# A change to a kernel

A Trainium2 kernel in raw Bass. Each change is traced through the code before it is run; then its result is given, and at the end why.

## The inputs

The reference program's inputs, by name, type and shape:

~~~text
x: float32 [8, 256, 256]
cond_64: float32 [8, 64]
fside_16xSxS_0: float32 [16, 256, 256]
mask_BxS_bk0: bool [8, 256]
L0_cond_wt: float32 [8, 256]
L0_cond_wg: float32 [8, 64]
L0_cond_w_gate: float32 [8, 256, 128]
L0_cond_w_up: float32 [8, 256, 128]
L0_cond_w_down: float32 [8, 128, 256]
L0_cond_sw_gate: float32 [256, 256]
L0_cond_sw_up: float32 [256, 256]
L0_cond_sw_down: float32 [256, 256]
L0_ffn_Wg: float32 [256, 8]
L0_ffn_bg: float32 [8]
L0_ffn_W1: float32 [8, 256, 512]
L0_ffn_b1: float32 [8, 512]
L0_ffn_W2: float32 [8, 512, 256]
L0_ffn_b2: float32 [8, 256]
L1_cond_g_in: float32 [256]
L1_cond_null_attn_bias: float32 [16]
L1_cond_Wq: float32 [256, 1024]
L1_cond_Wkv: float32 [256, 128]
L1_cond_Wo: float32 [1024, 256]
L1_cond_g_out: float32 [256]
L1_ffn_gate_w: float32 [16, 256]
L1_ffn_expert_bias: float32 [16]
L1_ffn_w1: float32 [16, 128, 256]
L1_ffn_b1: float32 [16, 128]
L1_ffn_w2: float32 [16, 256, 128]
L1_ffn_b2: float32 [16, 256]
L1_ffn_w3: float32 [16, 128, 256]
L1_ffn_b3: float32 [16, 128]
L1_ffn_sw1: float32 [256, 256]
L1_ffn_sb1: float32 [256]
L1_ffn_sw2: float32 [256, 256]
L1_ffn_sb2: float32 [256]
L1_ffn_sw3: float32 [256, 256]
L1_ffn_sb3: float32 [256]
~~~

## The kernel

This version passes the check below. Parts that the changes do not touch are left out, as marked.

~~~python
from contextlib import ExitStack
import concourse.bass as bass
from concourse import mybir
F32 = mybir.dt.float32
F16 = mybir.dt.float16
I32 = mybir.dt.int32
U32 = mybir.dt.uint32
U8 = mybir.dt.uint8
ALU = mybir.AluOpType
ACT = mybir.ActivationFunctionType
AX_X = mybir.AxisListType.X
P = 128
BATCH, SEQ, DIM = 8, 256, 256
TOKENS = BATCH * SEQ
TT = TOKENS // P
KD = DIM // P
PAIRS = 2 * TOKENS
RING = 4
ROWS = 8
AHEAD = 8
AHEAD_EARLY = 2
BY_GPSIMD = 5
HEADS, DH = 16, 64
QT = SEQ // P
KEYS0, KEYS1 = 1 + P, 1 + SEQ
KEYS = KEYS0 + KEYS1
LN_EPS = 1e-5
HIDDEN_KEY = 1e30
LOWEST = -3e38
NPAIR = HEADS // 2
QUAD = 4
CHUNKS = 2
def slot_tiles(experts):
    return (PAIRS - experts) // P + experts
def live(s0, off, n):
    return not isinstance(s0, int) or 0 <= s0 + off < n
def wait(eng, sem, value):
    if not isinstance(value, int) or value > 0:
        eng.wait_ge(sem, value)
def steps(eng, n, body, lead, lag, first=RING, by=RING):
    lo = max(first, -(-lag // by) * by)
    hi = lo + (n - lead - lo) // by * by
    for s in range(0, lo):
        body(s - s % by, s % by)
    with eng.Fori(lo // by, hi // by) as i:
        for u in range(by):
            body(i * by, u)
    for s in range(hi, n + lag):
        body(s - s % by, s % by)
def one(ap, i):
    return ap[:, bass.ds(i, 1), :].rearrange("p o n -> p (o n)")
class Ring:
    def __init__(self, sem, name, depth=RING):
        self.sems = [sem(f"{name}{r}") for r in range(depth)]
        self.count = [0] * depth
class Use:
    def __init__(self, ring, tiles, dmas=1):
        self.sems, self.dmas = ring.sems, dmas
        self.before = list(ring.count)
        depth = len(ring.sems)
        for r in range(depth):
            ring.count[r] += 16 * dmas * len(range(r, tiles, depth))
        self.after = list(ring.count)
# ... lines 64 to 78 left out
        self.combined = sem(f"{name}_combined")
        self.combine_step = sem(f"{name}_combine_step")
# ... lines 81 to 95 left out
    def __init__(self, sem, name, kept, xT, hT, parts, w_in, w_out, b_in):
        self.xT, self.hT, self.parts, self.w_in, self.w_out, self.b_in = xT, hT, parts, w_in, w_out, b_in
        self.kept = kept
        self.n_parts = parts.shape[2]
        self.h_mm = sem(f"{name}_h_mm")
        self.part_ready = sem(f"{name}_part_ready")
        self.h_leaky = sem(f"{name}_h_leaky") if b_in is None else None
        self.h_ready = sem(f"{name}_h_ready")
        self.y_mm = sem(f"{name}_y_mm")
        self.y_out = sem(f"{name}_y_out")
# ... lines 106 to 121 left out
        self.xn_ready = sem("c_xn_ready")
# ... lines 123 to 125 left out
        self.kT_ready = sem("c_kT_ready")
# ... lines 127 to 144 left out
        self.weighted = sem("c_weighted")
def build(nc, io):
    ctx = ExitStack()
    with ctx:
        def sb(name, shape, dt=F32):
            return ctx.enter_context(nc.sbuf_tensor(name, shape, dt))
        def sem(name):
            return ctx.enter_context(nc.semaphore(name))
        def carve(region, sizes):
            at, parts = 0, []
            for n in sizes:
                parts.append(region[:, at:at + n])
                at += n
            return parts
        x2 = sb("x2", [P, TT, DIM])
# ... lines 160 to 206 left out
        (c_xn, c_xnT, c_qT, c_kT, c_v, c_bm, c_sc, c_p, c_pT, c_oT, c_mp, c_small, c_gat) = carve(
            work, [512, 512, 512, 2 * KEYS1, 128, 2 * KEYS, 2 * KEYS, 2 * KEYS, 768, 2048, KEYS, 32, 1024])
        c_gat = c_gat.rearrange("p (r c n) -> p r c n", r=QT, c=2)
# ... lines 210 to 228 left out
        gates = sb("gates", [P, 2, TT])
# ... lines 230 to 266 left out
        psX = ctx.enter_context(nc.psum_tensor("psX", [P, 512], F32))
        psH = ctx.enter_context(nc.psum_tensor("psH", [P, 2, 512], F32))
        psHT = ctx.enter_context(nc.psum_tensor("psHT", [P, 2, 512], F32))
        psY = ctx.enter_context(nc.psum_tensor("psY", [P, 512], F32))
        psL = ctx.enter_context(nc.psum_tensor("psL", [P, 512], F32))
        psM = ctx.enter_context(nc.psum_tensor("psM", [P, 512], F32))
# ... lines 273 to 279 left out
        y0_dram = nc.dram_tensor("y0_scratch", [TOKENS, DIM], F32, kind="Internal").ap()
        z_dram = nc.dram_tensor("z_scratch", [TOKENS, DIM], F32, kind="Internal").ap()
        def by_tile(dram):
            return dram.rearrange("(t p) d -> t p d", p=P)
        def dram_tile(dram, t):
            return by_tile(dram)[bass.ds(t, 1), :, :].rearrange("o p d -> (o p) d")
# ... lines 286 to 289 left out
        def done_dmas(use, s0, off):
            each, depth = 16 * use.dmas, len(use.sems)
            return (each // depth) * s0 + each * (off // depth + 1) + use.before[off % depth]
        def wait_dma(eng, use, s0, off):
            eng.wait_ge(use.sems[off % RING], done_dmas(use, s0, off))
        def wait_slot_free(eng, use, s0, off):
            wait(eng, use.sems[off % RING], done_dmas(use, s0, off) - 16 * use.dmas)
        def wait_dmas(eng, use):
            for r in range(RING):
                eng.wait_ge(use.sems[r], use.after[r])
# ... lines 300 to 303 left out
        def is_ahead(s0, off):
            return isinstance(s0, int) and ROWS <= s0 + off < ROWS + AHEAD
        def slot_rows(s0, off):
            if is_ahead(s0, off):
                return xs_ahead[:, s0 + off - ROWS, :]
            r = off % ROWS
            return xs[:, r, :] if r < RING else xr[:, r - RING, :]
        def rows_landed(f, s0, off):
            if is_ahead(s0, off):
                pair = (s0 + off - ROWS) // 2
                return f.ahead.sems[pair], f.ahead.after[pair]
            skipped = 0 if isinstance(s0, int) and s0 + off < ROWS else AHEAD // ROWS
            return f.loaded.sems[off % ROWS], done_dmas(f.loaded, s0, off) - 16 * skipped
        def stage(name, experts, src, loads, eps):
            s = Stage(sem, name, experts, src, 16 * loads, eps)
            s.pair_dram = nc.dram_tensor(f"{name}_pairs", [PAIRS + s.NT * P, DIM], F32, kind="Internal").ap()
            s.slots_stored = Use(slots_stored, s.NT)
            s.gathered = Use(gathered, TT) if name != "b" else None
            s.token_stored = Use(tokens_stored, TT) if name == "b" else None
            return s
        def ffn(name, n, hw, hk, kind, st, w_in, w_out, b_in, b_out):
            f = Ffn(sem, name, n, hw, hk, kind, st, w_in, w_out, b_in, b_out)
            f.loaded = Use(rows_gathered, n - AHEAD)
            f.ahead = Use(rows_ahead, AHEAD // 2, dmas=2)
            f.h_read = f.h_ready if kind == "leaky" else f.h_pre
            return f
        A = stage("a", 8, io["x"], 4, 1e-20)
        B = stage("b", 8, y0_dram, 4, 1e-9)
        D = stage("d", 16, z_dram, 7, 1e-10)
# ... lines 333 to 342 left out
        def shared(name, kept, xT, hT, parts, n, w_in, w_out, b_in):
            return Shared(sem, name, kept, xT.rearrange("p (k t) -> p k t", k=KD),
                          hT.rearrange("p (r c t) -> p r c t", r=2, c=CHUNKS), parts.rearrange("p (r n t) -> p r n t", r=2, n=n),
                          w_in, w_out, b_in)
        A.shared = shared("as", A.tokT_ready, a_xT, a_hT, a_parts, 3, a_sgu, a_sdown, None)
        B.shared = None
        D.shared = shared("ds", D.tokT_ready, d_xT, d_hT, d_parts, 2, d_s13, d_s2, d_sb13)
        B.token_ready, D.token_ready = A.combined, sem("d_token_ready")
        A.ffn, B.ffn, D.ffn = fA, fB, fD
        class Experts:
            def __init__(self, eng, f):
                self.eng, self.f = eng, f
                self.registers = [eng.alloc_register(f"{f.name}_expert{r}") for r in range(RING)]
            def fetch(self, s0, o):
                if live(s0, o, self.f.n):
                    self.eng.reg_load(self.registers[o % RING], tile_expert[0:1, bass.ds(s0 + o, 1)])
            def of(self, o):
                return self.eng.snap(self.registers[o % RING], min_val=0, max_val=self.f.st.E - 1)
# ... lines 361 to 385 left out
        def pe_counts(pe, st):
            n = TT * st.E
            pe.wait_ge(st.onehot_ready, 1)
            oh_et = oh16[:, 0:n].rearrange("p (t e) -> p e t", e=st.E)
            pe.matmul(psM[:, 0:n], before16[:, :], oh_et, start=True, stop=True)
            pe.matmul(psM[:, 256:256 + n], ones16[:, :], oh_et, start=True, stop=True).then_inc(st.prefix_done, 1)
        def pe_invert(pe, st):
            eq = eq_tile[:, 0:2 * TT * st.NT].rearrange("p (k a) -> p k a", a=st.NT)
            for k in range(2 * TT):
                if k % QUAD == 0:
                    pe.wait_ge(st.eqrow_ready, k // QUAD + 1)
                c = k // TT
                last = pe.matmul(psL[:, 64 * c:64 * c + st.NT], eq_row[:, k, :], eq[:, k, :], start=(k % TT == 0), stop=(k % TT == TT - 1))
            last.then_inc(st.inv_done, 1)
# ... lines 400 to 412 left out
        def pe_shared_out(pe, sh, q):
            pe.wait_ge(sh.h_ready, CHUNKS * (q + 1))
            for i in range(QUAD):
                t = QUAD * q + i
                wait(pe, sh.y_out, t - 1)
                for c in range(CHUNKS):
                    last = pe.matmul(shared_y[t % 2], sh.hT[:, q % 2, c, i * P:(i + 1) * P], sh.w_out[:, c, :],
                                     start=(c == 0), stop=(c == CHUNKS - 1))
                last.then_inc(sh.y_mm, 1)
# ... lines 422 to 437 left out
        def act_shared(act, sh, kind):
            for i, q in ((0, None), (1, None), (2, 0), (3, None), (4, 1), (5, None), (6, None), (7, 2), (None, 3)):
                if i is not None and not (kind == "leaky" and i >= BY_GPSIMD):
                    act_shared_in(act, sh, i, kind)
                if q is not None:
                    for t in range(QUAD * q, QUAD * q + QUAD):
                        act.wait_ge(sh.y_mm, t + 1)
                        nc.scalar.copy(acc[:, t, :], shared_y[t % 2]).then_inc(sh.y_out, 1)
        def act_shared_in(act, sh, i, kind):
# ... lines 447 to 450 left out
            if i >= BY_GPSIMD:
                nc.scalar.activation(parts[:, 0, :], gate, ACT.Silu, bias=sh.b_in[:, c:c + 1]).then_inc(sh.part_ready, 1)
            elif kind == "leaky":
                nc.scalar.activation(parts[:, 0, :], gate, ACT.Relu).then_inc(sh.part_ready, 1)
                nc.scalar.activation(parts[:, 2, :], gate, ACT.Relu, scale=-0.01).then_inc(sh.part_ready, 1)
                nc.scalar.copy(parts[:, 1, :], up).then_inc(sh.part_ready, 1)
            else:
                nc.scalar.activation(parts[:, 0, :], gate, ACT.Silu, bias=sh.b_in[:, c:c + 1]).then_inc(sh.part_ready, 1)
                nc.scalar.activation(parts[:, 1, :], up, ACT.Identity, bias=sh.b_in[:, CHUNKS + c:CHUNKS + c + 1]
                                     ).then_inc(sh.part_ready, 1)
        def pool_shared_in(pool, sh, i, kind):
            q, c = i // CHUNKS, i % CHUNKS
            parts = sh.parts[:, c, :, :]
            pool.wait_ge(sh.part_ready, sh.n_parts * (i + 1))
            if kind == "leaky":
                pool.tensor_tensor(parts[:, 0, :], parts[:, 0, :], parts[:, 2, :], ALU.subtract).then_inc(sh.h_leaky, 1)
                pool.wait_ge(sh.h_leaky, i + 1)
            wait(pool, sh.y_mm, QUAD * (q - 1))
            pool.tensor_tensor(sh.hT[:, q % 2, c, :], parts[:, 0, :], parts[:, 1, :], ALU.mult).then_inc(sh.h_ready, 1)
        def pool_shared_and_gather(pool, st, kind):
            sh = st.shared
            for i in range(BY_GPSIMD):
                pool_shared_in(pool, sh, i, kind)
            pool_gather_rows(pool, st, 0, ROWS + AHEAD)
        def dve_shared(dve, sh, kind):
            for i in range(BY_GPSIMD, CHUNKS * TT // QUAD):
# ... lines 477 to 480 left out
                if kind == "leaky":
                    dve.wait_ge(sh.h_mm, i + 1)
                    nc.vector.tensor_scalar(act_gate, gate, 0.01, None, ALU.mult).then_inc(sh.h_leaky, 1)
                    dve.wait_ge(sh.h_leaky, BY_GPSIMD + 2 * (i - BY_GPSIMD) + 1)
                    nc.vector.tensor_tensor(act_gate, act_gate, gate, ALU.max).then_inc(sh.h_leaky, 1)
                    dve.wait_ge(sh.h_leaky, BY_GPSIMD + 2 * (i - BY_GPSIMD) + 2)
                    nc.vector.tensor_tensor(hidden, act_gate, up, ALU.mult).then_inc(sh.h_ready, 1)
                else:
                    dve.wait_ge(sh.part_ready, sh.n_parts * BY_GPSIMD + i - BY_GPSIMD + 1)
                    nc.vector.scalar_tensor_tensor(out=hidden, in0=up, scalar=sh.b_in[:, CHUNKS + c:CHUNKS + c + 1], in1=act_gate,
                                                   op0=ALU.add, op1=ALU.mult).then_inc(sh.h_ready, 1)
        def pe_ffn(pe, f):
            experts = Experts(pe, f)
# ... lines 494 to 533 left out
        def load_broadcast(eng, dst, name, s):
            ap = dst.rearrange("p a n -> p (a n)") if dst.ndim == 3 else dst
            eng.dma_start(ap, io[name].to_broadcast([P, io[name].shape[1]])).then_inc(s, 16)
        def act_router(act, st):
            def body(s0, u):
                t = s0 + u
                act.wait_ge(st.tok_turned, t + 1)
                if not st.shared:
                    wait(act, st.logits_done, t - 1)
                dst = st.shared.xT[:, :, bass.ds(t * P, P)] if st.shared else xrT[:, u % 2, :, :]
                nc.scalar.copy(dst, router_x[u % 2]).then_inc(st.tokT_ready, 1)
            steps(act, TT, body, 0, 0)
        def act_ffn(act, f):
            def copy_x(s0, o):
                t, h = s0 + o, o % 2
                act.wait_ge(f.turned, t + 1)
                wait(act, f.h_mm, t - 1)
                nc.scalar.copy(xT[:, h, :, :], ffn_x[h]).then_inc(f.xT_ready, 1)
# ... lines 552 to 615 left out
        def dve_route(dve, st):
            E, NT, n = st.E, st.NT, TT * st.E
            count = [0]
            def done(ins):
                count[0] += 1
                ins.then_inc(st.route_step, 1)
                dve.wait_ge(st.route_step, count[0])
            def te(ap):
                return ap[:, 0:n].rearrange("p (t e) -> p t e", e=E)
            def et(ap):
                return ap[:, 0:n].rearrange("p (e t) -> p e t", e=E)
            def as_te(ap):
                return ap[:, 0:n].rearrange("p (e t) -> p t e", e=E)
            def per_token(ap):
                return ap.unsqueeze(2).to_broadcast([P, TT, E])
# ... lines 631 to 665 left out
            dve.wait_ge(st.prefix_done, 1)
            dve.wait_ge(st.exp_done if st is D else st.exp_wanted, 1)
            within, total = et(psM[:, 0:256]), et(psM[:, 256:512])
            incl = rt_lg[:, 0:n]
# ... lines 670 to 697 left out
            for k in range(0, 2 * TT, QUAD):
                v.tensor_tensor(eq_row[:, k:k + QUAD, :], row_f[:, k:k + QUAD].unsqueeze(2).to_broadcast([P, QUAD, P]),
                                iota_p16[:, :].unsqueeze(1).to_broadcast([P, QUAD, P]), ALU.is_equal).then_inc(st.eqrow_ready, 1)
            dve.wait_ge(st.inv_done, 1)
            done(v.tensor_copy(inv_c[:, :, 0:NT], psL[:, 0:128].rearrange("p (c a) -> p c a", c=2)[:, :, 0:NT]))
# ... lines 703 to 733 left out
            done(v.tensor_tensor(gates[:, 0, :], w1, den, ALU.mult))
            v.tensor_tensor(gates[:, 1, :], w2, den, ALU.mult).then_inc(st.routed, 1)
            dve.wait_ge(st.routed, 4)
        def act_route(act, st):
            n = TT * st.E
            act.wait_ge(st.exp_wanted, 1)
            act_f, scale = {"a": (ACT.Exp, 0.5), "b": (ACT.Exp, 0.2), "d": (ACT.Sigmoid, 1.0)}[st.name]
            src = rt_lg if st is D else rt_sc
            nc.scalar.activation(rt_sc[:, 0:n], src[:, 0:n], act_f, scale=scale).then_inc(st.exp_done, 1)
        def pool_gather_rows(pool, st, first, last):
            f = st.ffn
            if first == 0:
# ... lines 746 to 748 left out
                elif st is D:
                    pool.wait_ge(C.z_stored, 16 * TT)
            for t in range(first, last):
                if t == ROWS + AHEAD_EARLY:
                    pool.wait_ge(st.routed, 4)
                elif t >= ROWS + AHEAD:
                    before = t - ROWS if t >= 2 * ROWS + AHEAD else t - ROWS - AHEAD
                    pool.wait_ge(f.turned, before + 1)
                landed, _ = rows_landed(f, 0, t)
                pool.indirect_dma_start(out=slot_rows(0, t), out_offset=None, in_=st.src,
                                        in_offset=bass.IndirectOffsetOnAxis(ap=inv[:, t:t + 1], axis=0)).then_inc(landed, 16)
        def pool_scatter_rows(pool, st, t):
            if t == 0:
                pool.wait_ge(st.routed, 3)
            pool.wait_ge(st.ffn.y_out, t + 1)
            pool.indirect_dma_start(out=st.pair_dram, out_offset=bass.IndirectOffsetOnAxis(ap=home[:, t:t + 1], axis=0),
                                    in_=ys[:, t % RING, :], in_offset=None).then_inc(st.slots_stored.sems[t % RING], 16)
        def pool_slots(pool, st, between=None):
            sent, behind = 0, ROWS + 4
            for t in range(ROWS + AHEAD, st.NT + behind):
                upto = t - behind if t >= 2 * ROWS + AHEAD else t - ROWS - AHEAD - 3
                for done in range(sent, upto + 1):
                    pool_scatter_rows(pool, st, done)
                sent = max(sent, upto + 1)
                if t < st.NT:
                    pool_gather_rows(pool, st, t, t + 1)
                if between is not None:
                    between(pool, t)
        def pair_rows(st, t):
            pairs = st.pair_dram[0:PAIRS, :].rearrange("(c t p) d -> t p c d", c=2, p=P)
            return pairs[bass.ds(t, 1), :, :, :].rearrange("o p c d -> (o p) c d")
        def sp_combine(sp, st, store):
            def load(s0, u):
                sp.dma_start(gat[:, u, :, :], pair_rows(st, s0 + u)).then_inc(st.gathered.sems[u], 16)
            wait_dmas(sp, st.slots_stored)
            for u in range(RING):
                load(0, u)
            def body(s0, u):
                sp.wait_ge(st.combined, s0 + u + 1)
                store(s0, u)
                if live(s0, u + RING, TT):
                    load(s0 + RING, u)
            steps(sp, TT, body, RING, 0)
        C = Attention(sem, 16 * 6)
        def pe_q(pe, pair, j, b):
            if j == 0:
                pe.wait_ge(C.xnT_ready, 2 * b + 2)
            wait(pe, C.qT_ready, pair)
            for k in range(KD):
                last = pe.matmul(psY[:, 0:SEQ], c_wq[:, k, j * P:(j + 1) * P], c_xnT[:, k, :],
                                 start=(k == 0), stop=(k == KD - 1))
            last.then_inc(C.q_mm, 1)
        def pe_scores(pe, g, h, b, odd):
            pe.wait_ge(C.qT_ready, 8 * b + h // 2 + 1)
            if h == 0:
                pe.wait_ge(C.kT_ready, 2 * b + 2)
            wait(pe, C.score_ready, g - 1)
            q = c_qT[:, (h // 2) % 2, :]
            pe.matmul(psH[:, h % 2, 0:KEYS0], q[:, 0:P], c_kT[odd][:, h % 2, 0:KEYS0], start=True, stop=True)
            pe.matmul(psH[:, h % 2, KEYS0:KEYS], q[:, P:2 * P], c_kT[odd][:, h % 2, :], start=True, stop=True
                      ).then_inc(C.s_mm, 1)
        def pe_turn(pe, g, h, b):
            pe.wait_ge(C.pn_ready, g + 1)
            wait(pe, C.pT_ready[h % 2], 8 * b + h // 2)
            for n, at in enumerate((1, KEYS0 + 1, KEYS0 + 1 + P)):
                last = pe.transpose(psHT[:, h % 2, n * P:(n + 1) * P], c_p[:, h % 2, at:at + P], ident[:, :])
            last.then_inc(C.p_turned, 1)
        def pe_sum(pe, pair, j, b):
            for s in C.pT_ready:
                pe.wait_ge(s, pair + 1)
            if j == 0:
                pe.wait_ge(C.v_ready, b + 1)
            wait(pe, C.o_ready, pair)
            for n, keys, queries in ((0, 0, slice(0, SEQ)), (1, 1, slice(P, SEQ))):
                at = slice(n * SEQ, n * SEQ + queries.stop - queries.start)
                for o in range(2):
                    last = pe.matmul(psL[DH * o:DH * o + DH, queries], c_v[:, keys, :], c_pT[:, o, at],
                                     start=(n == 0), stop=(n == 1))
            last.then_inc(C.pv_mm, 1)
        def pe_out(pe, b):
            pe.wait_ge(C.o_ready, 8 * b + 8)
            wait(pe, C.z_step, 2 * b)
            for i in range(QT):
                for j in range(NPAIR):
                    last = pe.matmul(psM[:, i * DIM:(i + 1) * DIM], c_oT[:, j, i * P:(i + 1) * P], c_wo[:, j, :],
                                     start=(j == 0), stop=(j == NPAIR - 1))
            last.then_inc(C.wo_mm, 1)
        def pe_rows(pe, b):
            pe.wait_ge(C.xn_ready, 2 * b + 2)
            wait(pe, C.v_ready, b)
            for i in range(QT):
                for k in range(KD):
                    last = pe.transpose(rows_x[:, k, i, :], c_xn[:, i, k * P:(k + 1) * P], ident[:, :])
            last.then_inc(C.xn_turned, 1)
        def pe_kv(pe, b):
            pe.wait_ge(C.xnT_ready, 2 * b + 2)
            for k in range(KD):
                pe.matmul(keys_x, c_wkk[:, k, :], c_xnT[:, k, :],
                          start=(k == 0), stop=(k == KD - 1))
            for i in range(QT):
                for k in range(KD):
                    last = pe.matmul(values_x[:, i, :], c_xnT[:, k, i * P:(i + 1) * P], c_wvv[:, k, :],
                                     start=(k == 0), stop=(k == KD - 1))
            last.then_inc(C.kv_mm, 1)
        def pe_batch(pe, b, odd, first, last):
            for h in range(HEADS):
                g = 16 * b + h
                if not (last and h >= 14):
                    pe_scores(pe, g + 2, (h + 2) % HEADS, b + (h + 2) // HEADS, (odd + (h + 2) // HEADS) % 2)
                if h % 2 == 0 and not (last and h >= 12):
                    j = (h + 4) // 2
                    pe_q(pe, 8 * b + j, j % NPAIR, b + j // NPAIR)
                if h == 2 and not first:
                    pe_out(pe, b - 1)
                if h % 2 == 1 and h > 1:
                    pe_sum(pe, 8 * b + h // 2 - 1, h // 2 - 1, b)
                elif h == 1 and not first:
                    pe_sum(pe, 8 * b - 1, NPAIR - 1, b - 1)
                if h == 10 and not last:
                    pe_rows(pe, b + 1)
                if h == 11 and not last:
                    pe_kv(pe, b + 1)
                pe_turn(pe, g, h, b)
        def batches(eng, batch):
            batch(eng, 0, 0, True, False)
            with eng.Fori(0, (BATCH - 2) // 2) as i:
                for u in (1, 2):
                    batch(eng, 2 * i + u, u % 2, False, False)
            batch(eng, BATCH - 1, 1, False, True)
        def pe_attention(pe):
            pe.wait_ge(C.kT_fixed, 8)
            pe_rows(pe, 0)
            pe_kv(pe, 0)
            pe_q(pe, 0, 0, 0)
            pe_q(pe, 1, 1, 0)
            pe_scores(pe, 0, 0, 0, 0)
            pe_scores(pe, 1, 1, 0, 0)
            batches(pe, pe_batch)
            pe_sum(pe, NPAIR * BATCH - 1, NPAIR - 1, BATCH - 1)
            pe_out(pe, BATCH - 1)
        def act_rowsT(act, b):
            act.wait_ge(C.xn_turned, b + 1)
            wait(act, C.q_mm, 8 * b)
            wait(act, C.kv_mm, b)
            for k in range(KD):
                nc.scalar.activation(c_xnT[:, k, :], rows_x[:, k, :, :].rearrange("p i n -> p (i n)"), ACT.Identity,
                                     scale=g_in[:, k:k + 1]).then_inc(C.xnT_ready, 1)
        def act_mask(act, b):
            wait(act, C.bm_ready, 16 * b)
            m = mask8[:, bass.ds(b, 1), :].rearrange("p o n -> p (o n)")
            for dst, src in ((c_mp[:, 1:KEYS0], m[:, 0:P]), (c_mp[:, KEYS0 + 1:KEYS], m)):
                nc.scalar.activation(dst, src, ACT.Copy, scale=-HIDDEN_KEY, bias=HIDDEN_KEY).then_inc(C.mask_ready, 1)
        def act_q(act, pair, j):
            act.wait_ge(C.q_mm, pair + 1)
            wait(act, C.s_mm, 2 * pair - 2)
            nc.scalar.mul(c_qT[:, j % 2, :], psY[:, 0:SEQ], -(float(DH) ** -0.5)).then_inc(C.qT_ready, 1)
        def act_exp(act, g, h):
            act.wait_ge(C.score_ready, g + 1)
            wait(act, C.p_turned, g - 1)
            for i, (a, z) in enumerate(((0, KEYS0), (KEYS0, KEYS))):
                nc.scalar.activation(c_p[:, h % 2, a:z], c_sc[:, h % 2, a:z], ACT.Exp, scale=-1.0,
                                     bias=c_min[:, h % 2, i:i + 1], accum_out=c_sum[:, h % 2, i:i + 1]
                                     ).then_inc(C.p_ready, 1)
        def act_pT(act, g, h, b):
            act.wait_ge(C.p_turned, g + 1)
            wait(act, C.pv_mm, 8 * b + h // 2)
            nc.scalar.copy(c_pT[:, 0, :], psHT[:, 0, 0:3 * P]).then_inc(C.pT_ready[0], 1)
        def act_o(act, pair, j, b):
            act.wait_ge(C.pv_mm, pair + 1)
            if j == 0:
                wait(act, C.wo_mm, b)
            nc.scalar.activation(c_oT[:, j, :], psL[:, 0:SEQ], ACT.Identity, bias=nv2[:, 0:1]).then_inc(C.o_ready, 1)
        def act_batch(act, b, odd, first, last):
            for h in range(HEADS):
                g = 16 * b + h
                if h % 2 == 1:
                    act_pT(act, g - 1, h - 1, b)
                if not (last and h >= 14):
                    act_exp(act, g + 2, (h + 2) % HEADS)
                if h % 2 == 0 and not (last and h >= 12):
                    j = (h + 4) // 2
                    act_q(act, 8 * b + j, j % NPAIR)
                if h == 10 and not last:
                    act_rowsT(act, b + 1)
                if h == 13 and not last:
                    act_mask(act, b + 1)
                if h % 2 == 1 and h > 1:
                    act_o(act, 8 * b + h // 2 - 1, h // 2 - 1, b)
                elif h == 1 and not first:
                    act_o(act, 8 * b - 1, NPAIR - 1, b - 1)
        def act_attention(act):
            act_rowsT(act, 0)
            act_mask(act, 0)
            act_q(act, 0, 0)
            act_q(act, 1, 1)
            act_exp(act, 0, 0)
            act_exp(act, 1, 1)
            batches(act, act_batch)
            act_o(act, 8 * BATCH - 1, NPAIR - 1, BATCH - 1)
        def dve_first(dve, b):
            dve.wait_ge(C.pairs_loaded, 32 * b + 32)
            for i in range(QT):
                row = one(x2[:, :, :], 2 * b + i)
                nc.vector.scalar_tensor_tensor(out=row, in0=c_gat[:, i, 0, :], scalar=gates[:, 0, bass.ds(2 * b + i, 1)], in1=row,
                                               op0=ALU.mult, op1=ALU.add).then_inc(B.combine_step, 1)
        def dve_second(dve, b):
            dve.wait_ge(B.combine_step, 2 * b + 2)
            for i in range(QT):
                row = one(x2[:, :, :], 2 * b + i)
                nc.vector.scalar_tensor_tensor(out=row, in0=c_gat[:, i, 1, :], scalar=gates[:, 1, bass.ds(2 * b + i, 1)], in1=row,
                                               op0=ALU.mult, op1=ALU.add).then_inc(B.combined, 1)
        def dve_row_stats(dve, b):
            for i in range(QT):
                nc.vector.bn_stats(in_stats[:, i, :], one(x2[:, :, :], 2 * b + i)).then_inc(C.stat, 1)
        def dve_row_moments(dve, b):
            for i in range(QT):
                nc.vector.bn_aggr(in_mv[:, i, :], in_stats[:, i, :]).then_inc(C.mom_done, 1)
        def dve_row_variances(dve, b):
            dve.wait_ge(C.mom_done, 2 * b + 2)
            nc.vector.tensor_scalar(in_rstd[:, :], in_mv[:, :, 1:2].rearrange("p i o -> p (i o)"), LN_EPS, None, ALU.add
                                    ).then_inc(C.var_done, 1)
        def dve_rows(dve, b):
            dve.wait_ge(C.rstd_done, b + 1)
            wait(dve, C.xn_turned, b)
            for i in range(QT):
                nc.vector.tensor_scalar(c_xn[:, i, :], one(x2[:, :, :], 2 * b + i), in_mv[:, i, 0:1], in_rstd[:, i:i + 1],
                                        ALU.subtract, ALU.mult).then_inc(C.xn_ready, 1)
        def dve_k(dve, b, odd):
            dve.wait_ge(C.kv_mm, b + 1)
            wait(dve, C.s_mm, 16 * b - 16)
            for o in range(2):
                half = slice(DH * o, DH * o + DH)
                nc.vector.tensor_copy(c_kT[odd][half, o, 1:KEYS1], keys_x[half, :]
                                      ).then_inc(C.kT_ready, 1)
        def dve_v(dve, b):
            dve.wait_ge(C.kv_mm, b + 1)
            wait(dve, C.pv_mm, 8 * b)
            nc.vector.tensor_tensor(c_v, values_x[:, :, 0:DH], nvb[:, :].unsqueeze(1).to_broadcast([P, QT, DH]), ALU.subtract
                                    ).then_inc(C.v_ready, 1)
        def dve_scores(dve, g, h):
            for i, (a, z) in enumerate(((0, KEYS0), (KEYS0, KEYS))):
                last = nc.vector.tensor_tensor_reduce(c_sc[:, h % 2, a:z], psH[:, h % 2, a:z], c_bm[:, h % 2, a:z], 1.0, -LOWEST,
                                                      ALU.add, ALU.min, c_min[:, h % 2, i:i + 1])
            last.then_inc(C.score_ready, 1)
        def dve_scores_wait(dve, g):
            dve.wait_ge(C.s_mm, g + 1)
            dve.wait_ge(C.bm_ready, g + 1)
        def dve_sums(dve, g, h):
            dve.wait_ge(C.p_ready, 2 * g + 2)
            nc.vector.reciprocal(c_rec[:, h % 2, :], c_sum[:, h % 2, :]).then_inc(C.rec_ready, 1)
        def dve_norm(dve, g, h):
            dve.wait_ge(C.rec_ready, g + 1)
            nc.vector.tensor_scalar(c_p[:, h % 2, 1:KEYS0], c_p[:, h % 2, 1:KEYS0], c_rec[:, h % 2, 0:1], None, ALU.mult)
            own = c_p[:, h % 2, KEYS0 + 1:KEYS]
            nc.vector.tensor_scalar(own, own, c_rec[:, h % 2, 1:2], None, ALU.mult).then_inc(C.pn_ready, 1)
        def dve_pT(dve, g, h, b):
            dve.wait_ge(C.p_turned, g + 1)
            wait(dve, C.pv_mm, 8 * b + h // 2)
            nc.vector.tensor_copy(c_pT[:, 1, :], psHT[:, 1, 0:3 * P]).then_inc(C.pT_ready[1], 1)
        def dve_out_stats(dve):
            for i in range(QT):
                nc.vector.bn_stats(out_stats[:, i, :], psM[:, i * DIM:(i + 1) * DIM]).then_inc(C.ao_stat, 1)
        def dve_out_moments(dve):
            for i in range(QT):
                nc.vector.bn_aggr(out_mv[:, i, :], out_stats[:, i, :]).then_inc(C.out_mom, 1)
        def dve_out_variances(dve, b):
            dve.wait_ge(C.out_mom, 2 * b + 2)
            nc.vector.tensor_scalar(out_rstd[:, :], out_mv[:, :, 1:2].rearrange("p i o -> p (i o)"), LN_EPS, None, ALU.add
                                    ).then_inc(C.out_var, 1)
        def dve_out(dve, b):
            dve.wait_ge(C.out_rstd, b + 1)
            for i in range(QT):
                nc.vector.tensor_scalar(one(acc[:, :, :], 2 * b + i), psM[:, i * DIM:(i + 1) * DIM], out_mv[:, i, 0:1],
                                        out_rstd[:, i:i + 1], ALU.subtract, ALU.mult).then_inc(C.z_step, 1)
        def dve_batch(dve, b, odd, first, last):
            for h in range(HEADS):
                g = 16 * b + h
                if h == 9 and not last:
                    dve_rows(dve, b + 1)
                if h == 4 and not first:
                    dve.wait_ge(C.wo_mm, b)
                if h == 5 and not first:
                    dve.wait_ge(C.ao_stat, 2 * b)
                if h == 5 and not last:
                    dve.wait_ge(B.combined, 2 * b + 4)
                if h == 6 and not last:
                    dve.wait_ge(C.stat, 2 * b + 4)
                if not (last and h >= 14):
                    dve_scores_wait(dve, g + 2)
                if not (last and h >= 15):
                    dve_sums(dve, g + 1, (h + 1) % HEADS)
                if not (last and h >= 14):
                    dve_scores(dve, g + 2, (h + 2) % HEADS)
                if h == 13 and not last:
                    dve_k(dve, b + 1, 1 - odd)
                if h == 4 and not first:
                    dve_out_stats(dve)
                if h == 5 and not first:
                    dve_out_moments(dve)
                if h == 5 and not last:
                    dve_row_stats(dve, b + 1)
                if h == 6 and not last:
                    dve_row_moments(dve, b + 1)
                if h % 2 == 1:
                    dve_pT(dve, g, h, b)
                if not (last and h >= 15):
                    dve_norm(dve, g + 1, (h + 1) % HEADS)
                if h == 1 and not first:
                    dve_v(dve, b)
                if h == 5 and not first:
                    dve_out_variances(dve, b - 1)
                if h == 8 and not first:
                    dve_out(dve, b - 1)
                if not last:
                    if h == 6:
                        dve_row_variances(dve, b + 1)
        def dve_attention(dve):
            dve.wait_ge(fB.y_out, B.NT)
            for k in c_kT:
                nc.vector.memset(k[DH:P, 0, :], 0.0).then_inc(C.kT_fixed, 1)
                nc.vector.memset(k[0:DH, 1, :], 0.0).then_inc(C.kT_fixed, 1)
                nc.vector.tensor_copy(k[0:DH, 0, 0:1], nk2[0:DH, :]).then_inc(C.kT_fixed, 1)
                nc.vector.tensor_copy(k[DH:P, 1, 0:1], nk2[DH:P, :]).then_inc(C.kT_fixed, 1)
            dve.wait_ge(x_loaded, 16)
            dve_first(dve, 0)
            dve_second(dve, 0)
            dve.wait_ge(B.combined, 2)
            dve_row_stats(dve, 0)
            dve.wait_ge(C.stat, 2)
            dve_row_moments(dve, 0)
            dve_row_variances(dve, 0)
            dve_rows(dve, 0)
            dve_k(dve, 0, 0)
            dve_v(dve, 0)
            for g in range(2):
                dve_scores_wait(dve, g)
                dve_scores(dve, g, g)
            dve_sums(dve, 0, 0)
            dve_norm(dve, 0, 0)
            batches(dve, dve_batch)
            dve.wait_ge(C.wo_mm, BATCH)
            dve_out_stats(dve)
            dve.wait_ge(C.ao_stat, TT)
            dve_out_moments(dve)
            dve_out_variances(dve, BATCH - 1)
            dve_out(dve, BATCH - 1)
        def pool_bm(pool, b, g, h):
            if h == 0:
                pool.wait_ge(C.mask_ready, 2 * b + 2)
            wait(pool, C.score_ready, g - 1)
            pool.tensor_tensor(c_bm[:, h % 2, :], c_mp, c_bias[:, h, :], ALU.subtract).then_inc(C.bm_ready, 1)
        def pool_pairs(pool, b, i, c):
            if i == 0 and c == 0:
                pool.wait_ge(C.pairs_loaded, 32 * b + 32)
            row, result, n = one(x2[:, :, :], 2 * b + i), c_gat[:, i, c, :], 4 * b + 2 * i + c - 4
            pool.tensor_tensor(result, result, gates[:, c, bass.ds(2 * b + i, 1)].to_broadcast([P, DIM]), ALU.mult
                               ).then_inc(C.weighted, 1)
            pool.wait_ge(C.weighted, n + 1)
            if c == 1:
                pool.wait_ge(B.combine_step, 2 * b + i + 1)
            pool.tensor_tensor(row, row, result, ALU.add).then_inc(B.combined if c else B.combine_step, 1)
        def pool_row_rstd(pool, b):
            pool.wait_ge(C.var_done, b + 1)
            pool.tensor_tensor(in_rstd[:, :], in_rstd[:, :], minus_half[:, 0:QT], ALU.pow).then_inc(C.rstd_done, 1)
        def pool_add_bias(pool, b):
            pool.wait_ge(C.xn_ready, 2 * b + 2)
            for i in range(QT):
                row = one(x2[:, :, :], 2 * b + i)
                pool.tensor_tensor(row, row, d_sb2[:, :], ALU.add).then_inc(C.x_biased, 1)
        def pool_out_rstd(pool, b):
            pool.wait_ge(C.out_var, b + 1)
            pool.tensor_tensor(out_rstd[:, :], out_rstd[:, :], minus_half[:, 0:QT], ALU.pow).then_inc(C.out_rstd, 1)
        def pool_out(pool, b):
            pool.wait_ge(C.z_step, 2 * b + 2)
            for i in range(QT):
                row = one(acc[:, :, :], 2 * b + i)
                pool.tensor_tensor(row, row, g_out[:, :], ALU.mult).then_inc(D.token_ready, 1)
        def pool_batch(pool, b, odd, first, last):
            for h in range(HEADS):
                g = 16 * b + h
                if h == 9:
                    pool_add_bias(pool, b)
                if h < 2 * QT and not last:
                    pool_pairs(pool, b + 1, h // 2, h % 2)
                if not (last and h >= 14):
                    pool_bm(pool, b + (h + 2) // HEADS, g + 2, (h + 2) % HEADS)
                if h == 6 and not first:
                    pool_out_rstd(pool, b - 1)
                if h == 7 and not last:
                    pool_row_rstd(pool, b + 1)
                if h == 11 and not first:
                    pool_out(pool, b - 1)
        def pool_biases(pool, t):
            n = t - RING - 20
            if n == 0:
                pool.wait_ge(C.loaded, C.loads)
            if n in (0, 1):
                a = (0, KEYS0)[n]
                pool.tensor_copy(c_bias[:, :, a:a + 1].rearrange("p h o -> p (h o)"), nullb[:, :]).then_inc(C.bias_ready, 1)
            elif n in (2, 4):
                a = (1, KEYS0 + 1 + P)[(n - 2) // 2]
                own = c_bias[:, :, a:a + P]
                pool.affine_select(out=own, in_=own, compare_op=ALU.is_ge, fill=-HIDDEN_KEY, base=0,
                                   pattern=[[0, HEADS], [-1, P]], channel_multiplier=1).then_inc(C.bias_ready, 1)
        def pool_attention(pool):
            for a in (0, KEYS0):
                pool.memset(c_mp[:, a:a + 1], 0.0).then_inc(C.bias_ready, 1)
            pool.wait_ge(C.bias_ready, 6)
            pool_row_rstd(pool, 0)
            pool_bm(pool, 0, 0, 0)
            pool_bm(pool, 0, 1, 1)
            batches(pool, pool_batch)
            pool_out_rstd(pool, BATCH - 1)
            pool_out(pool, BATCH - 1)
        def sp_pairs(sp, b):
            wait(sp, B.combined, 2 * b)
            for i in range(QT):
                sp.dma_start(c_gat[:, i, :, :], pair_rows(B, 2 * b + i)).then_inc(C.pairs_loaded, 16)
        def sp_store_z(sp, b):
            sp.wait_ge(D.token_ready, 2 * b + 2)
            for i in range(QT):
                sp.dma_start(dram_tile(z_dram, 2 * b + i), one(acc[:, :, :], 2 * b + i)).then_inc(C.z_stored, 16)
        def sp_load_d(sp):
            sp.wait_ge(fB.y_out, B.NT)
            for dst, name in ((d_w13, "d_w13"), (d_w2, "d_w2"), (d_s13, "d_s13"), (d_s2, "d_s2"), (d_sb13, "d_sb13")):
                sp.dma_start(dst, io[name]).then_inc(D.weights_loaded, 16)
            for dst, name in ((d_b13, "d_b13"), (d_b2, "d_b2")):
                load_broadcast(sp, dst, name, D.weights_loaded)
        def sp_attention(sp):
            wait_dmas(sp, B.slots_stored)
            sp_pairs(sp, 0)
            sp_pairs(sp, 1)
            sp_load_d(sp)
            with sp.Fori(2, BATCH) as b:
                sp_pairs(sp, b)
                sp_store_z(sp, b - 2)
            sp_store_z(sp, BATCH - 2)
            sp_store_z(sp, BATCH - 1)
        def dve_combine(dve, st, tile):
            def body(s0, u):
                t = s0 + u
                wait_dma(dve, st.gathered, s0, u)
                tile(s0, u, t)
            steps(dve, TT, body, 0, 0)
        def weighted(st, c, u, t, dst, base):
            return nc.vector.scalar_tensor_tensor(out=dst, in0=gat[:, u, c, :], scalar=gates[:, c, bass.ds(t, 1)], in1=base,
                                                  op0=ALU.mult, op1=ALU.add)
        block = ctx.enter_context(nc.Block())
        out_stored = Use(tokens_stored, TT)
        first = [(a_wt, "a_wt"), (condT, "condT"), (a_wgT, "a_wgT")]
        def load_all(eng, pairs, s):
            for dst, name in pairs:
                eng.dma_start(dst[:], io[name]).then_inc(s, 16)
        @block.sync
        def _(sp):
# ... lines 1204 to 1211 left out
            def store_y0(s0, u):
                sp.dma_start(dram_tile(y0_dram, s0 + u), xr[:, u, :]).then_inc(B.token_stored.sems[u], 16)
            sp_combine(sp, A, store_y0)
            sp.wait_ge(fB.turned, RING)
            sp.dma_start(x2[:, :, :], x_tiles).then_inc(x_loaded, 16)
            for n, (dst, name) in enumerate(((c_wq, "c_wq"), (c_wkk, "c_wkk"), (c_wvv, "c_wvv"), (c_wo, "c_wo"))):
                sp.wait_ge(fB.turned, 2 * RING + 2 * n)
# ... lines 1219 to 1224 left out
            def store_out(s0, u):
                sp.dma_start(dram_tile(io["out"], s0 + u), xr[:, u, :]).then_inc(out_stored.sems[u], 16)
# ... lines 1227 to 1283 left out
        def _(pe):
            pe.wait_ge(consts_made, n_made)
            pe.wait_ge(first_loaded, 16 * len(first))
            pe_router(pe, A, a_wt)
            pe.wait_ge(cond_step, 1)
# ... lines 1289 to 1313 left out
        def _(dve):
            dve.wait_ge(first_loaded, 16 * len(first))
            for b in range(BATCH):
                last = nc.vector.tensor_scalar(cg[:, b, :], a_wgT[:, :], condT[:, b:b + 1], None, ALU.mult)
# ... lines 1318 to 1325 left out
            def combine_a(s0, u, t):
                wait(dve, B.tok_turned, t - RING + 1)
                wait_slot_free(dve, B.token_stored, s0, u)
                weighted(A, 0, u, t, xr[:, u, :], one(acc[:, :, :], t)).then_inc(A.combine_step, 1)
                dve.wait_ge(A.combine_step, t + 1)
                weighted(A, 1, u, t, xr[:, u, :], xr[:, u, :]).then_inc(A.combined, 1)
            dve_combine(dve, A, combine_a)
            dve.wait_ge(consts_loaded, n_consts)
# ... lines 1334 to 1339 left out
            def add_x(s0, u):
                row = one(acc[:, :, :], s0 + u)
                dve.wait_ge(D.shared.y_out, s0 + u + 1)
                nc.vector.tensor_tensor(row, row, one(x2[:, :, :], s0 + u), ALU.add).then_inc(C.base_ready, 1)
            dve.wait_ge(C.x_biased, TT)
            steps(dve, TT, add_x, 0, 0)
            dve_ffn(dve, fD)
            def combine_d(s0, u, t):
                wait_slot_free(dve, out_stored, s0, u)
                weighted(D, 0, u, t, xr[:, u, :], one(acc[:, :, :], t)).then_inc(D.combine_step, 1)
                dve.wait_ge(D.combine_step, t + 1)
                weighted(D, 1, u, t, xr[:, u, :], xr[:, u, :]).then_inc(D.combined, 1)
            dve.wait_ge(C.base_ready, TT)
            dve_combine(dve, D, combine_d)
def layout(inputs):
    import numpy as np
    def rows(w):
        return np.ascontiguousarray(w.reshape(-1, 128, w.shape[-1]).transpose(1, 0, 2))
    def expert_rows(w):
        e, k, n = w.shape
        return np.ascontiguousarray(w.reshape(e, k // 128, 128, n).transpose(2, 0, 1, 3))
# ... lines 1361 to 1402 left out
def kernel(**inputs):
# ... lines 1404 to 1408 left out
    for name, a in layout(inputs).items():
        arrays[f"in_{name}"] = a
        io[name] = nc.dram_tensor(f"in_{name}", a.shape, mybir.dt.from_np(a.dtype), kind="ExternalInput").ap()
    io["out"] = nc.dram_tensor("out", (TOKENS, DIM), F32, kind="ExternalOutput").ap()
# ... lines 1413 to 1416 left out
~~~

## The check

Each version is built for the chip and then run in the instruction-level simulator with its race detector on. The run must end, and the outputs must be finite and agree with the reference within bounds. A version can fail by a data race, a semaphore race, a deadlock, NaN or inf, wrong values, a read of memory that it has not written, or a refusal by the build. The simulator fills memory that was never written with NaN and refuses most reads of bytes that still belong to an earlier tile. The race detector takes semaphore waits and drains, with what follows from them, as order. Queue order serves between TensorE's matmuls and transposes, except in the row-tile case below; on another engine it does not order a compute instruction's write after an earlier compute instruction's read, whatever the distance. It also counts as data races, when nothing orders them, two engines on one PSUM bank and 32-partition quadrant, reads included; two matmuls from different row tiles of one tiling mode into one bank and quadrant; and two Pool instructions in which different Q7 cores both read or both write the same 16 partitions, the cores being counted from each operand's start partition. A wait on an engine's compute instruction covers its earlier compute instructions. Most reads of SBUF or PSUM bytes last written under another tensor's name are refused, padding included.

## Change 1, to the kernel above

~~~diff
--- before.py
+++ after.py
@@ -800,8 +800,8 @@
             last.then_inc(C.q_mm, 1)
         def pe_scores(pe, g, h, b, odd):
             pe.wait_ge(C.qT_ready, 8 * b + h // 2 + 1)
-            if h == 0:
-                pe.wait_ge(C.kT_ready, 2 * b + 2)
+            if h < 2:
+                pe.wait_ge(C.kT_ready, 2 * b + h + 1)
             wait(pe, C.score_ready, g - 1)
             q = c_qT[:, (h // 2) % 2, :]
             pe.matmul(psH[:, h % 2, 0:KEYS0], q[:, 0:P], c_kT[odd][:, h % 2, 0:KEYS0], start=True, stop=True)
@@ -866,7 +866,7 @@
                     pe_sum(pe, 8 * b - 1, NPAIR - 1, b - 1)
                 if h == 10 and not last:
                     pe_rows(pe, b + 1)
-                if h == 11 and not last:
+                if h == 12 and not last:
                     pe_kv(pe, b + 1)
                 pe_turn(pe, g, h, b)
         def batches(eng, batch):
@@ -930,7 +930,7 @@
                     act_q(act, 8 * b + j, j % NPAIR)
                 if h == 10 and not last:
                     act_rowsT(act, b + 1)
-                if h == 13 and not last:
+                if h == 12 and not last:
                     act_mask(act, b + 1)
                 if h % 2 == 1 and h > 1:
                     act_o(act, 8 * b + h // 2 - 1, h // 2 - 1, b)
@@ -1057,7 +1057,7 @@
                     dve_v(dve, b)
                 if h == 5 and not first:
                     dve_out_variances(dve, b - 1)
-                if h == 8 and not first:
+                if h == 10 and not first:
                     dve_out(dve, b - 1)
                 if not last:
                     if h == 6:
@@ -1097,21 +1097,26 @@
                 pool.wait_ge(C.mask_ready, 2 * b + 2)
             wait(pool, C.score_ready, g - 1)
             pool.tensor_tensor(c_bm[:, h % 2, :], c_mp, c_bias[:, h, :], ALU.subtract).then_inc(C.bm_ready, 1)
-        def pool_pairs(pool, b, i, c):
-            if i == 0 and c == 0:
+        def pool_pairs_wait(pool, b, h):
+            if h == 0:
                 pool.wait_ge(C.pairs_loaded, 32 * b + 32)
-            row, result, n = one(x2[:, :, :], 2 * b + i), c_gat[:, i, c, :], 4 * b + 2 * i + c - 4
-            pool.tensor_tensor(result, result, gates[:, c, bass.ds(2 * b + i, 1)].to_broadcast([P, DIM]), ALU.mult
-                               ).then_inc(C.weighted, 1)
-            pool.wait_ge(C.weighted, n + 1)
-            if c == 1:
-                pool.wait_ge(B.combine_step, 2 * b + i + 1)
-            pool.tensor_tensor(row, row, result, ALU.add).then_inc(B.combined if c else B.combine_step, 1)
+            else:
+                pool.wait_ge(C.weighted, 4 * b - 4 + h)
+            if h > 0 and h % 2 == 0:
+                pool.wait_ge(B.combine_step, 2 * b + h // 2)
+        def pool_pairs(pool, b, h):
+            if h > 0:
+                i, c = divmod(h - 1, 2)
+                row = one(x2[:, :, :], 2 * b + i)
+                pool.tensor_tensor(row, row, c_gat[:, i, c, :], ALU.add).then_inc(B.combined if c else B.combine_step, 1)
+            if h < 2 * QT:
+                i, c = divmod(h, 2)
+                result, gate = c_gat[:, i, c, :], gates[:, c, bass.ds(2 * b + i, 1)]
+                pool.tensor_tensor(result, result, gate.to_broadcast([P, DIM]), ALU.mult).then_inc(C.weighted, 1)
         def pool_row_rstd(pool, b):
             pool.wait_ge(C.var_done, b + 1)
             pool.tensor_tensor(in_rstd[:, :], in_rstd[:, :], minus_half[:, 0:QT], ALU.pow).then_inc(C.rstd_done, 1)
         def pool_add_bias(pool, b):
-            pool.wait_ge(C.xn_ready, 2 * b + 2)
             for i in range(QT):
                 row = one(x2[:, :, :], 2 * b + i)
                 pool.tensor_tensor(row, row, d_sb2[:, :], ALU.add).then_inc(C.x_biased, 1)
@@ -1126,12 +1131,16 @@
         def pool_batch(pool, b, odd, first, last):
             for h in range(HEADS):
                 g = 16 * b + h
-                if h == 9:
-                    pool_add_bias(pool, b)
-                if h < 2 * QT and not last:
-                    pool_pairs(pool, b + 1, h // 2, h % 2)
+                if h <= 2 * QT and not last:
+                    pool_pairs_wait(pool, b + 1, h)
+                if h == 10:
+                    pool.wait_ge(C.xn_ready, 2 * b + 2)
                 if not (last and h >= 14):
                     pool_bm(pool, b + (h + 2) // HEADS, g + 2, (h + 2) % HEADS)
+                if h <= 2 * QT and not last:
+                    pool_pairs(pool, b + 1, h)
+                if h == 10:
+                    pool_add_bias(pool, b)
                 if h == 6 and not first:
                     pool_out_rstd(pool, b - 1)
                 if h == 7 and not last:
~~~

### Trace

1. The hunks, in order.
 - `pe_scores`: the single wait `kT_ready >= 2b+2` at h=0 becomes 2b+1 at h=0 and 2b+2 at h=1.
 - `pe_batch`: `pe_kv(b+1)` moves from h=11 to h=12 (keys_x, values_x, `kv_mm`).
 - `act_batch`: `act_mask(b+1)` moves from h=13 to h=12 (c_mp, `mask_ready`).
 - `dve_batch`: `dve_out(b-1)` moves from h=8 to h=10 (psM, acc, `z_step`).
 - `pool_pairs`: split into a wait part and a body that adds item h-1 and multiplies item h (c_gat, x2, `weighted`, `combine_step`, `combined`). `pool_add_bias` loses its inner wait.
 - `pool_batch`: waits go before `pool_bm`, work after it; the bias add and its `xn_ready` wait move from h=9 to h=10.

2. Does head 1 read keys not yet written? `dve_k` writes `c_kT[odd][half, o, 1:KEYS1]` for o=0, then o=1, each with `.then_inc(C.kT_ready, 1)`. Batch b therefore takes the count from 2b to 2b+1 (o=0) and 2b+2 (o=1). Head 0 reads `c_kT[odd][:, 0, ...]` and waits 2b+1; head 1 reads plane 1 and waits 2b+2. For b=0 the values are 1 and 2; for b=7, 15 and 16. Zeros and the null column are covered by `pe.wait_ge(C.kT_fixed, 8)`. Heads 2 to 15 follow head 1's wait on PE. Only DVE increments the semaphore, so no other increment can meet either value.

3. `pe_kv` at h=12 now follows `pe_q(8b+8)`, which itself has `pe.wait_ge(C.xnT_ready, 2 * b + 2)` for batch b+1. That count comes from `act_rowsT` at ACT h=10, which needs `xn_turned` (PE h=10) and `q_mm >= 8b+8` (pair 8b+7, PE h=10, issued before `pe_rows`). PE h=12 thus needs nothing later than itself. DVE consumes `kv_mm` in `dve_k` at h=13, after scores(15), whose matmul is at PE h=13; PE h=14 then waits `kT_ready`. No cycle appears.

4. Which bank holds keys_x and values_x? Those definitions are in lines left out. Could they share psY, so that kv writes collide with `act_q`'s read of q(8b+8)? The printed order before the change answers for the keys: kv at h=11 was followed by `pe_q` at h=12, waiting only on qT, while `dve_k` reads the keys at DVE h=13, so psY would already have been unordered. For values, `pe_sum` at h=13 into psL, scores into psH, turns into psHT and `pe_out` at h=2 into psM carry no wait on the next batch's `v_ready`. `pe_rows` does carry `wait(pe, C.v_ready, b)`, which fits psX, the only bank attention does not otherwise name. On psX, `xnT_ready` orders ACT's reads before kv and `v_ready` orders DVE's reads before the next rows. The Trainium skill's PSUM page makes collisions a matter of bank and quadrant, so this placement matters. The exact views remain unseen, and nothing printed contradicts psX.

5. `act_mask` at ACT h=12 waits `bm_ready >= 16(b+1)`, so bias-mask 15 must be finished; this guards c_mp against its last reader. Pool makes it at h=13, waiting `score_ready >= 16b+14`, i.e. scores through 13, issued at DVE h=11. Does any of that need ACT beyond h=12? DVE h=11 needs p_ready of head 12 (`act_exp` at ACT h=10) and the matmul for 13 (PE h=11, qT pair 6 from ACT h=8). Pool before h=13 needs `z_step` from DVE h=10. None of these needs ACT's later work. Pool's h=14 then finds `mask_ready >= 2(b+1)+2`. The earlier place shortens slack without closing a loop.

6. `dve_out` at h=10: `out_rstd` comes from Pool h=6. `out_mv` and `out_rstd` are next rewritten at h=5 of the following batch. `pe_out(b)` keeps `wait(pe, C.z_step, 2 * b)`, so psM is not overwritten early. Pool's `pool_out` at h=11 waits `z_step >= 2b`. DVE h=10 needs bm(12), which Pool issues at h=10; scores(13) needs bm(13), issued at Pool h=11 ahead of `pool_out`. Pool's `xn_ready >= 2b+2` at h=10 concerns batch b, already produced in the preceding batch (or the prologue). Were rows_x in psM, the move would matter because `dve_rows` now precedes `dve_out`; step 4's psX reading is what separates them.

7. Pool pairs, run for the first trip with argument b=1.
 - h=0: wait pairs_loaded 64; bm(2); multiply (0,0), weighted 1.
 - h=1: wait weighted 1; add (0,0), combine_step from 2 to 3; multiply (0,1), weighted 2.
 - h=2: wait weighted 2 and combine_step 3; add (0,1), combined 3; multiply (1,0), weighted 3.
 - h=3: wait weighted 3; add (1,0), combine_step 4; multiply (1,1), weighted 4.
 - h=4: wait weighted 4 and combine_step 4; add (1,1), combined 4.

 For b=4 the weighted waits are 13 to 16, after 12 earlier multiplies; for b=7, 25 to 28. Both combine_step waits are 2b+1 and 2b+2, matching the base of 2 left by `dve_first`.

8. Does overlap of add h-1 and multiply h touch the same bytes? Add reads c_gat item h-1 and updates an x2 row; multiply updates item h in place. They are disjoint. The GPSIMD page says consecutive Pool instructions are no barrier between cores; here every operand is on 128 partitions from 0, and the waits exist for the real dependences besides. `sp_pairs` refills c_gat only after `B.combined` 2b, which the last add at h=4 meets. gates and x2 are SBUF, and `to_broadcast` is the operand form already used.

9. `dve.wait_ge(B.combined, 2 * b + 4)` at DVE h=5 now depends on Pool h=4. Pool h=4 issues bm(6) after `score_ready >= 16b+5`, meaning scores(4) from DVE h=2. Pool does not need DVE h=5, so DVE is released. `dve_row_moments` and Pool h=7's rstd follow in the old order.

10. The bias add: the wait removed inside is restored at h=10 before bm, for all eight batches including the last, so `x_biased` still reaches 16. `xn_ready` follows DVE's normalising read of the rows, and through `combined` the Pool adds that wrote them. `add_x` waits for `x_biased` TT.

11. All printed dependences remain ordered. The riskiest new access is the head-0 key read after only one increment, closed by `dve_k`'s o=0-then-o=1 increments; the moved `pe_kv` is next, with its PSUM views unseen. The forecast is a pass.

Verdict before the run: it passes the check (chance of passing: 88 in 100).

### Result

The version passed the check.

## Why change 1 passed

A near version deadlocked:

~~~text
DeadlockException: Deadlock detected!
simulate(): machine quiescent with 6 timeline(s) still parked — deadlock:
  Core 0: DVE waits for PE, PE waits for DVE.
  The program has branches, so an instruction said to be still to come may never run.
  Core 0: DVE is stuck at I-10674 (EventSemaphore, just before kernel.py:998): c_s_mm (Sem232) is 16 and must be >= 17. PE I-7110 (Matmult, kernel.py:808) would add 1, but comes 2 instructions after I-7108, where PE is stuck; 47 more instructions would add to it.
[cut]
~~~

From that version to this one (the hunks that bear on the fault; 5 others are left out):

~~~diff
--- before.py
+++ after.py
@@ -801,6 +801,6 @@
         def pe_scores(pe, g, h, b, odd):
             pe.wait_ge(C.qT_ready, 8 * b + h // 2 + 1)
-            if h == 0:
-                pe.wait_ge(C.kT_ready, 2 * b + 2)
+            if h < 2:
+                pe.wait_ge(C.kT_ready, 2 * b + h + 1)
             wait(pe, C.score_ready, g - 1)
             q = c_qT[:, (h // 2) % 2, :]
@@ -1040,5 +1040,5 @@
                 if not (last and h >= 14):
                     dve_scores(dve, g + 2, (h + 2) % HEADS)
-                if h == 14 and not last:
+                if h == 13 and not last:
                     dve_k(dve, b + 1, 1 - odd)
                 if h == 4 and not first:
~~~

The place most easily broken is the hand-over of new keys between batches. On DVE, `dve_scores_wait(dve, g + 2)` stands ahead of `dve_k` inside one trip of the loop. On PE, head 0 of the next batch waits for `kT_ready` before its score matmuls. The line `if h == 13 and not last: dve_k(dve, b + 1, 1 - odd)` keeps this right: the keys are written one trip before DVE waits for head 0's scores at h=14.

The near version had `dve_k` at h=14. In batch 0 its h=14 first waits `s_mm` >= 17, for g=16. The message reports 16, with PE two instructions short of the `Matmult` that would add one. PE's scores for g=16 need `kT_ready` >= 4, which only `dve_k(1)`, behind DVE's wait, can supply. That PE is parked on `kT_ready` is likely: the message gives "PE waits for DVE" but not the semaphore. `score_ready` needs only 15, and DVE had already raised it to 16.

Splitting the wait into 2b+1 and 2b+2 would not cure h=14, since head 0 still needs the first increment (not run). `pe_kv` at h=12 comes early enough for `dve_k` at h=13. The rule is in-order waiting in each queue, shown by the code and the message.

On a chip. No chip run of this version is shown, and a pass in the simulator leaves that open.

The trace in hindsight. The forecast was right. Step 3 decided it: `dve_k` at h=13 after scores(15), then PE h=14 waiting for `kT_ready`. The near version's run shows that moving `dve_k` past that point closes the cycle.

Step 4 has one false phrase: "waiting only on qT". At h=12 `pe_q` gets j=0, so it also waits `C.xnT_ready` for 2(b+1)+2 = 2b+4. Neither wait covers DVE's read of the keys, so its inference stands. Step 4's psX placement, and the aside on psM in step 6, rest on left-out lines. The pass shows that the simulator found no PSUM conflict, without showing which bank is used. The recounts in steps 2, 5, 7 and 9 hold.

To carry over. When a producer, or the wait for its result, is moved within software-pipelined loops, check on the producer's own queue that no earlier wait in that trip depends on what it produces, including the first head of the next batch.
